# A change to a kernel

A Trainium2 kernel in raw Bass. Each change is traced through the code before it is run; then its result is given, and at the end why.

## The inputs

From the reference program:

~~~python
kernel_name = 'mk_decoder_postln_d2_seqx_r8_4a923c'
~~~

The reference program's inputs, by name, type and shape:

~~~text
x: float32 [16, 128, 128]
ctx_1024: float32 [16, 77, 128]
mask_1x1xSxS2_bk1: bool [1, 1, 128, 77]
L0_attn_in_proj_w: float32 [512, 128]
L0_attn_conv_w: float32 [256, 1, 4]
L0_attn_conv_b: float32 [256]
L0_attn_x_proj_w: float32 [40, 256]
L0_attn_dt_proj_w: float32 [256, 8]
L0_attn_dt_proj_b: float32 [256]
L0_attn_A_log: float32 [256, 16]
L0_attn_D: float32 [256]
L0_attn_out_proj_w: float32 [128, 256]
L0_attn_gate_w: float32 [8, 128]
L0_attn_w1: float32 [8, 512, 128]
L0_attn_w2: float32 [8, 128, 512]
L0_xattn_Wq: float32 [128, 128]
L0_xattn_bq: float32 [128]
L0_xattn_Wk: float32 [128, 128]
L0_xattn_bk: float32 [128]
L0_xattn_Wv: float32 [128, 128]
L0_xattn_bv: float32 [128]
L0_ffn_Wq: float32 [128, 128]
L0_ffn_bq: float32 [128]
L0_ffn_Wk: float32 [128, 128]
L0_ffn_bk: float32 [128]
L0_ffn_Wv: float32 [128, 128]
L0_ffn_bv: float32 [128]
L0_ffn_Wp: float32 [128, 128]
L0_ffn_bp: float32 [128]
L0_ffn_Wr: float32 [15, 128]
L0_ffn_br: float32 [15]
L0_ffn_Ws: float32 [2, 128]
L0_ffn_bs: float32 [2]
L0_ffn_temperature: float32 [16, 1, 1]
L0_ffn_query_embedding: float32 [16, 1, 8]
L1_attn_W_in: float32 [128, 512]
L1_attn_conv_w: float32 [4, 256]
L1_attn_conv_b: float32 [256]
L1_attn_W_x: float32 [256, 40]
L1_attn_W_dt: float32 [8, 256]
L1_attn_b_dt: float32 [256]
L1_attn_A_log: float32 [256, 16]
L1_attn_D: float32 [256]
L1_attn_W_out: float32 [256, 128]
L1_xattn_Wq: float32 [128, 128]
L1_xattn_bq: float32 [128]
L1_xattn_Wk: float32 [128, 128]
L1_xattn_bk: float32 [128]
L1_xattn_Wv: float32 [128, 128]
L1_xattn_bv: float32 [128]
L1_xattn_Wo: float32 [128, 128]
L1_xattn_bo: float32 [128]
L1_ffn_w_g: float32 [128, 8]
L1_ffn_c_fc: float32 [8, 128, 512]
L1_ffn_c_proj: float32 [8, 512, 128]
~~~

## The kernel

This version passes the check below. Parts that the changes do not touch are left out, as marked.

~~~python
from contextlib import ExitStack
import numpy as np
import concourse.bass as bass
from concourse import mybir
F32 = mybir.dt.float32
BF16 = mybir.dt.bfloat16
U32 = mybir.dt.uint32
U8 = mybir.dt.uint8
ALU = mybir.AluOpType
ACT = mybir.ActivationFunctionType
AX = mybir.AxisListType
B, L, D = 16, 128, 128
CTX = 77
SEQ = 4
TOK = SEQ * L
GROUPS = B // SEQ
DI, NS, RANK, CONV = 256, 16, 8, 4
HALF = DI // 128
HEADS, DH = 16, 8
EXPERTS, HID = 8, 512
SLICES = HID // 128
CAPACITY = 640
TILES = B
ROUTED, SHARED = 15, 2
VALUES_AT = 32
LOG_EXP = "natural_log_exp_and_others"
NEG = float(np.finfo(np.float32).min)
PARAMS = [
# ... lines 29 to 41 left out
COLUMN = {}
WIDTH = 0
# ... lines 44 to 47 left out
    def __init__(self, engine, semaphore, base=0):
        self.engine, self.semaphore, self.base, self.n = engine, semaphore, base, 0
# ... lines 50 to 53 left out
    def wait(self, n):
        self.engine.wait_ge(self.semaphore, self.base + n)
    def link(self, instruction):
        self.wait(self.mark(instruction))
DVE_LINKS = 113
DVE_LINKS_2 = 10
def decoder_kernel(nc, x_t, ctx_t, params, selectors, w_in, w_out, mask, out):
    with ExitStack() as ctx:
        def sb(name, shape, dt=F32):
            return ctx.enter_context(nc.sbuf_tensor(name, shape, dt))
        semaphores = {}
        def S(name):
            if name not in semaphores:
                semaphores[name] = ctx.enter_context(nc.semaphore(name))
            return semaphores[name]
        ps = ctx.enter_context(nc.psum_tensor("ps", [128, 8, 512], F32))
        pw = sb("pw", [128, WIDTH])
# ... lines 71 to 73 left out
        x_in = sb("x_in", [128, TOK])
        ctx_in = sb("ctx_in", [128, SEQ * CTX])
        xn = x1 = x3 = sb("odd_result", [128, TOK])
# ... lines 77 to 80 left out
        rs = sb("rs", [128, TOK])
# ... lines 82 to 133 left out
        def W(name):
            a, b = COLUMN[name]
            return pw[:, a:b]
# ... lines 137 to 144 left out
        def held(quad):
            at = 64 * (quad // 2)
            odd = quad % 2
            return (slice(at + 32 * odd, at + 32 * odd + 32), slice(at + 32 - 32 * odd, at + 64 - 32 * odd),
                    slice(odd * L, (odd + 1) * L))
        PHASE = {"x": 0, "f": 1, "r": 2}
        def seqs(ap, width=L):
            return ap.rearrange("p (s t) -> p s t", s=SEQ)
        ident = W("ident")
        idle = sb("idle", [128, 1])
        LN_EPS = sb("ln_eps", [128, 1])
        block = ctx.enter_context(nc.Block())
        B_BANK, C_BANK = (0, 6), (1, 7)
        NORMS = 7
        CENTRE, MEAN = [0] * NORMS + [7], [1] * NORMS + [6]
        @block.sync
        def _(sp):
            sp.dma_start(pw[:, :], params).then_inc(S("params_in"), 16)
            sp.dma_start(sel[:, :, :], selectors).then_inc(S("sel_in"), 16)
            sp.dma_start(mask8[:, :], mask).then_inc(S("mask_in"), 16)
            sp.dma_start(x_in[:, :], x_t[:, 0:TOK]).then_inc(S("x_in"), 16)
            sp.dma_start(ctx_in[:, :], ctx_t[:, 0:SEQ * CTX]).then_inc(S("ctx_in"), 16)
            with sp.Fori(1, GROUPS) as g:
                sp.wait_ge(S("x_used"), g)
                sp.dma_start(x_in[:, :], x_t[:, bass.ts(g, TOK)]).then_inc(S("x_in"), 16)
                sp.wait_ge(S("ctx_used"), g)
                sp.dma_start(ctx_in[:, :], ctx_t[:, bass.ts(g, SEQ * CTX)]).then_inc(S("ctx_in"), 16)
            sp.sem_inc(S("out_free"), 1)
            with sp.Fori(0, GROUPS) as g:
                sp.wait_ge(S("out_ready"), g + 1)
                sp.dma_start(out[:, bass.ts(g, TOK)], yout[:, :]).then_inc(S("stored"), 16)
                sp.wait_ge(S("stored"), g * 16 + 16)
                sp.sem_inc(S("out_free"), 1)
        @block.gpsimd
        def _(pool):
            for l in range(2):
                pool.dma_start(moe_in[:, l, :, :], w_in[:, l, :, :]).then_inc(S(f"moe_in{l}"), 16)
                pool.dma_start(moe_out[:, l, :, :, :], w_out[:, l, :, :, :]).then_inc(S(f"moe_in{l}"), 16)
            def head_rows(a, g):
                for j in range(SEQ):
                    nth = (g * 3 + PHASE[a]) * SEQ + j
                    now = slice(j * L, (j + 1) * L)
                    pool.wait_ge(S("sums_inverse"), nth + 1)
                    for quad in range(4):
                        top, bottom, cols = held(quad)
                        rows = slice(32 * quad, 32 * quad + 32)
                        ins = pool.tensor_tensor(hT[rows, now], heads[top, j % 2, cols], rec[rows, :], ALU.mult)
                    if a == "f":
                        ins.then_inc(S("head_done"), 1)
                        continue
                    ins.then_inc(S("head_over_sum"), 1)
                    pool.wait_ge(S("head_over_sum"), g * 2 * SEQ + (SEQ if a == "r" else 0) + j + 1)
                    if a == "x":
                        pool.tensor_tensor(res[:, now], hT[:, now], x1[:, now], ALU.add).then_inc(S("head_done"), 1)
                    else:
                        pool.tensor_tensor(hT[:, now], hT[:, now], keep_row[:, :],
                                           ALU.mult).then_inc(S("head_done"), 1)
            with pool.Fori(0, GROUPS) as g:
                for l in range(2):
                    turn = g * 2 + l
                    pool.wait_ge(S("dtu"), turn + 1)
                    for n in range(NS):
                        pool.wait_ge(S("b_copied"), turn * NS + n + 1)
                        if n >= 2:
                            pool.wait_ge(S("hc"), turn * NS + n - 1)
                        pool.tensor_tensor(hs[:, n % 2, :, :], dtu[:, :, :],
                                           b_sb[n % 2][:, :].unsqueeze(1).broadcast_to([128, HALF, TOK]),
                                           ALU.mult).then_inc(S("dbu"), 1)
                    for a in ("x", "f") if l == 0 else ("r",):
                        head_rows(a, g)
        @block.tensor
        def _(pe):
            def norm(i, g, src, gate):
                if i < NORMS:
                    nth, cth = g * NORMS + i, g * (NORMS - 2) + i - 2
                else:
                    nth, cth = g + GROUPS * NORMS, g + GROUPS * (NORMS - 2)
                if gate:
                    gate()
                if i >= 2:
                    pe.matmul(ps[:, CENTRE[i], :], W("center"), src, start=True, stop=True).then_inc(S("centred"), 1)
                pe.wait_ge(S("squared"), nth + 1)
                pe.matmul(ps[:, MEAN[i], :], W("mean"), sq[:, :], start=True, stop=True).then_inc(S("var"), 1)
            def mamba(l, g, src):
                turn = g * 2 + l
                for m in range(4):
                    pe.matmul(ps[:, m, :], W(f"in_w{l}")[:, m * 128:(m + 1) * 128], src,
                              start=True, stop=True).then_inc(S("proj"), 1)
                pe.wait_ge(S("u_ready"), turn * HALF + HALF)
                for bank, a, n in ((4, 0, RANK), (5, RANK, 2 * NS)):
                    for h in range(HALF):
                        mm = pe.matmul(ps[0:n, bank, :], W(f"x_w{l}")[:, h * 40 + a:h * 40 + a + n], u[:, h, :],
                                       start=(h == 0), stop=(h == HALF - 1))
                    mm.then_inc(S("xdbl"), 1)
                pe.wait_ge(S("dtl"), turn + 1)
                for h in range(HALF):
                    pe.matmul(ps[:, 6 + h, :], W(f"dt_w{l}")[0:RANK, h * 128:(h + 1) * 128], dtl[:, :],
                              start=True, stop=True).then_inc(S("dt_mm"), 1)
                pe.wait_ge(S("bc_split"), turn + 1)
                pe.wait_ge(S("z_silu"), turn * HALF + HALF)
                def add_up(n):
                    for h in range(HALF):
                        mm = pe.matmul(ps[:, 4 + h, :], ident, yacc[:, h, :] if n < 0 else hc[:, n % 2, h, :],
                                       start=(n < 0), stop=(n == NS - 1))
                    mm.then_inc(S("summed"), 1)
                def b_row(n):
                    if n >= 2:
                        pe.wait_ge(S("b_copied"), turn * NS + n - 1)
                    pe.matmul(ps[:, B_BANK[n % 2], :], sel[:, n, :], bcs[:, :], start=True,
                              stop=True).then_inc(S("b_row"), 1)
                def c_row(n):
                    if n >= 2:
                        pe.wait_ge(S("hc"), turn * NS + n - 1)
                    pe.matmul(ps[:, C_BANK[n % 2], :], sel[:, NS + n, :], bcs[:, :], start=True,
                              stop=True).then_inc(S("c_row"), 1)
                b_row(0)
                c_row(0)
                pe.wait_ge(S("seeded"), turn + 1)
                add_up(-1)
                pe.wait_ge(S("dtu"), turn + 1)
                b_row(1)
                c_row(1)
                b_row(2)
                for n in range(NS - 1):
                    if n + 3 < NS:
                        b_row(n + 3)
                    if n + 2 < NS:
                        c_row(n + 2)
                    else:
                        pe.wait_ge(S("hc"), turn * NS + n + 1)
                    add_up(n)
                pe.wait_ge(S("hc"), turn * NS + NS)
                add_up(NS - 1)
                pe.wait_ge(S("gated"), turn + 1)
                for h in range(HALF):
                    mm = pe.matmul(ps[:, 4, :], W(f"out_w{l}")[:, h * D:(h + 1) * D], yacc[:, h, :],
                                   start=(h == 0), stop=(h == HALF - 1))
                mm.then_inc(S("mamba_out"), 1)
            def experts(l, g, src, gates_ready, last=None):
# ... lines 284 to 291 left out
                def spread(e):
                    if e == 0:
                        pe.wait_ge(S("gates_split"), l * GROUPS + g + 1)
                    if e >= 2 or last is not None:
                        pe.wait_ge(S(f"gate_copied{l}"), g * EXPERTS + e - 1)
                    pe.matmul(ps[:, 4 + e % 2, :], sel[:, e, :], bcs[:, :], start=True,
                              stop=True).then_inc(S(f"gate_spread{l}"), 1)
                for i in range(EXPERTS * SLICES):
# ... lines 300 to 306 left out
                    if i == 2:
# ... lines 308 to 310 left out
                        mm.then_inc(S("gates_turned"), 1)
                    if i and f == 0:
                        spread(e - 1)
                    if last is not None and i == 6:
                        pe.matmul(ps[:, CENTRE[7], :], W("center"), res[:, :], start=True,
                                  stop=True).then_inc(S("centred"), 1)
                    if last is not None and i == 10:
                        pe.wait_ge(S("squared"), last + GROUPS * NORMS + 1)
                        pe.matmul(ps[:, MEAN[7], :], W("mean"), sq[:, :], start=True, stop=True).then_inc(S("var"), 1)
                spread(EXPERTS - 1)
                down(EXPERTS * SLICES - 1)
            def values(src, n, bank, w, rows):
                for j in range(SEQ):
                    mm = pe.matmul(ps[0:rows, bank, j * D:(j + 1) * D], src[:, j * rows:(j + 1) * rows], w,
                                   start=True, stop=True)
                mm.then_inc(S(n), 1)
            def attend(a, g, keys, halves):
# ... lines 328 to 335 left out
                def scores(k, part):
                    j, half = divmod(k, halves)
                    if k:
                        pe.wait_ge(S("scores_readr" if a == "r" else f"shifted{a}"), (g * steps + k - 1) * 2 + part + 1)
                    for local in range(part * 2 * per_bank, (part + 1) * 2 * per_bank):
                        quad, i = divmod(half * quads * 4 + local, 4)
# ... lines 342 to 370 left out
                for k in range(2):
                    for part in range(2):
                        scores(k, part)
                for b in range(len(blocks) + 2):
                    if b < len(blocks):
                        turn(b)
                    if b >= 2:
                        product(b - 2)
                    k, w = divmod(b, per_step)
                    if w >= 2 and k + 2 < steps:
                        scores(k + 2, w - 2)
            pe.wait_ge(S("params_in"), 16)
            pe.wait_ge(S("sel_in"), 16)
            pe.wait_ge(S("keep"), 1)
            pe.matmul(ps[:, 7, 0:L], keep[:, 0:1].to_broadcast([128, 128]), ident,
                      start=True, stop=True).then_inc(S("keep_spread"), 1)
            with pe.Fori(0, GROUPS) as g:
                norm(0, g, None, None)
                pe.wait_ge(S("n0"), g + 1)
                mamba(0, g, xn[:, :])
                norm(1, g, None, None)
                pe.wait_ge(S("n1"), g + 1)
                for j in range(SEQ):
                    mm = pe.matmul(ps[:, 6, j * EXPERTS:(j + 1) * EXPERTS], xm[:, j * L:(j + 1) * L], W("gate0"),
                                   start=True, stop=True)
                mm.then_inc(S("logits0"), 1)
                pe.wait_ge(S("moe_in0"), 32)
                experts(0, g, xm[:, :], lambda: pe.wait_ge(S("gates0"), g + 1))
                norm(2, g, res[:, :], lambda: pe.wait_ge(S("res2"), g + 1))
                pe.wait_ge(S("n2"), g + 1)
                pe.matmul(ps[:, 0, :], W("xq"), x1[:, :], start=True, stop=True).then_inc(S("q_mm_x"), 1)
# ... lines 402 to 408 left out
                attend("x", g, L + CTX, 2)
                norm(3, g, res[:, :], lambda: pe.wait_ge(S("head_done"), (g * 3 + 0) * SEQ + SEQ))
                pe.wait_ge(S("n3"), g + 1)
                pe.matmul(ps[:, 0, :], W("fq"), x2[:, :], start=True, stop=True).then_inc(S("q_mm_f"), 1)
# ... lines 413 to 426 left out
                                   start=True, stop=True)
                mm.then_inc(S("gates_f_spread"), 1)
                pe.wait_ge(S("gated_f"), g + 1)
                pe.matmul(ps[:, 4, :], W("fp"), qt[:, :], start=True, stop=True).then_inc(S("proj_f"), 1)
                norm(4, g, res[:, :], lambda: pe.wait_ge(S("res4"), g + 1))
                pe.wait_ge(S("n4"), g + 1)
                mamba(1, g, x3[:, :])
                norm(5, g, res[:, :], lambda: pe.wait_ge(S("res5"), g + 1))
                pe.wait_ge(S("n5"), g + 1)
                pe.matmul(ps[:, 0, :], W("rq"), x4[:, :], start=True, stop=True)
                pe.matmul(ps[:, 1, :], W("rqs"), x4[:, :], start=True, stop=True).then_inc(S("q_mm_r"), 1)
                pe.matmul(ps[:, 2, 0:SEQ * CTX], W("rk"), ctx_in[:, :], start=True, stop=True)
                pe.matmul(ps[:, 3, 0:SEQ * CTX], W("rks"), ctx_in[:, :], start=True, stop=True).then_inc(S("k_mm_r"), 1)
                values(ctx_in[:, :], "ctx_used", 4, W("rv"), CTX)
                pe.wait_ge(S("qkv_r"), g + 1)
                attend("r", g, CTX, 1)
                pe.wait_ge(S("head_done"), (g * 3 + 2) * SEQ + SEQ)
                pe.matmul(ps[:, 4, :], W("ro"), hT[:, :], start=True, stop=True).then_inc(S("proj_r"), 1)
                norm(6, g, res[:, :], lambda: pe.wait_ge(S("res6"), g + 1))
            pe.wait_ge(S("n6"), GROUPS)
            for t in range(TILES):
                mm = pe.matmul(ps[:, 6, t * EXPERTS:(t + 1) * EXPERTS], x5[:, t * L:(t + 1) * L], W("gate1"),
                               start=True, stop=True)
            mm.then_inc(S("logits1"), 1)
            pe.wait_ge(S("picked"), 1)
# ... lines 452 to 455 left out
            pe.wait_ge(S("ranked"), 1)
            gates1 = lambda g: (lambda: pe.wait_ge(S("gates1"), g + 1))
            experts(1, 0, x5[:, 0:TOK], gates1(0))
            with pe.Fori(1, GROUPS) as g:
                experts(1, g, x5[:, bass.ts(g, TOK)], gates1(g), last=g - 1)
            norm(7, GROUPS - 1, res[:, :], lambda: pe.wait_ge(S("res7"), GROUPS))
        @block.scalar
        def _(act):
            def norm(i, g, src, wait):
                if i < NORMS:
                    nth, cth = g * NORMS + i, g * (NORMS - 2) + i - 2
                else:
                    nth, cth = g + GROUPS * NORMS, g + GROUPS * (NORMS - 2)
                if i >= 2:
                    act.wait_ge(S("centred"), cth + 1)
                    src = ps[:, CENTRE[i], :]
                else:
                    wait()
                act.activation(sq[:, :], src, ACT.Square).then_inc(S("squared"), 1)
                if i < 2:
                    act.wait_ge(S("guarded"), g * 2 + i + 1)
                    act.activation(rs[:, :], rs[:, :], ACT.Ln).then_inc(S("log"), 1)
                    act.wait_ge(S("log"), nth + 1)
                    act.activation(rs[:, :], rs[:, :], ACT.Exp, scale=-0.5).then_inc(S("rsqrt"), 1)
                else:
                    root(i, nth)
            def root(i, nth):
                act.wait_ge(S("var"), nth + 1)
                act.activation(rs[:, :], ps[:, MEAN[i], :], ACT.Ln, bias=LN_EPS[:, 0:1]).then_inc(S("log"), 1)
                act.wait_ge(S("log"), nth + 1)
                act.activation(rs[:, :], rs[:, :], ACT.Exp, scale=-0.5).then_inc(S("rsqrt"), 1)
            def mamba(l, g):
                turn = g * 2 + l
                for m in range(HALF):
                    act.wait_ge(S("proj"), turn * 4 + m + 1)
                    act.activation(xp[:, m, :, CONV - 1:], seqs(ps[:, m, :]), ACT.Copy).then_inc(S("x_padded"), 1)
                for m in range(HALF):
                    act.wait_ge(S("proj"), turn * 4 + HALF + m + 1)
                    act.activation(sz[:, m, :], ps[:, HALF + m, :], ACT.Silu).then_inc(S("z_silu"), 1)
                for m in range(HALF):
                    act.wait_ge(S("conv"), turn * HALF + m + 1)
                    act.activation(u[:, m, :], cv[:, m, :], ACT.Silu,
                                   bias=W(f"conv_b{l}")[:, m:m + 1]).then_inc(S("u_ready"), 1)
                act.preload_act_table_set(LOG_EXP)
                act.wait_ge(S("xdbl"), turn * 2 + 1)
                act.activation(dtl[:, :], ps[0:RANK, 4, :], ACT.Copy).then_inc(S("dtl"), 1)
                act.wait_ge(S("u_ready"), turn * HALF + HALF)
                for m in range(HALF):
                    ins = act.activation(yacc[:, m, :], u[:, m, :], ACT.Copy, scale=W(f"d{l}")[:, m:m + 1])
                ins.then_inc(S("seeded"), 1)
                for m in range(HALF):
                    act.wait_ge(S("dt_mm"), turn * HALF + m + 1)
                    ins = act.activation(ab[:, m, :], ps[:, 6 + m, :], ACT.Abs, bias=W(f"dt_b{l}")[:, m:m + 1])
                ins.then_inc(S("abs_z"), 1)
                act.wait_ge(S("abs_z"), turn + 1)
                act.activation(ab, ab, ACT.Exp, scale=-1.0).then_inc(S("exp_z"), 1)
                act.preload_act_table_set("natural_log")
                act.wait_ge(S("one_plus"), turn + 1)
                act.activation(lb, u1, ACT.Ln).then_inc(S("ln_z"), 1)
                act.preload_act_table_set(LOG_EXP)
                act.wait_ge(S("delta"), turn + 1)
                def copy_b(n):
                    act.wait_ge(S("b_row"), turn * NS + n + 1)
                    if n >= 2:
                        act.wait_ge(S("dbu"), turn * NS + n - 1)
                    act.activation(b_sb[n % 2][:, :], ps[:, B_BANK[n % 2], :], ACT.Copy).then_inc(S("b_copied"), 1)
                copy_b(0)
                for n in range(NS):
                    if n + 1 < NS:
                        copy_b(n + 1)
                    if n >= 2:
                        act.wait_ge(S("scan"), turn * NS + n - 1)
                    for m in range(HALF):
                        ins = act.activation(dA[:, n % 2, m, :, 1:], seqs(dl[:, m, :])[:, :, 1:], ACT.Exp,
                                             scale=a_neg[:, l, m, n:n + 1])
                    ins.then_inc(S("decay"), 1)
            def experts(l, g, last=None):
                def copy_gates(e):
                    act.wait_ge(S(f"gate_spread{l}"), g * EXPERTS + e + 1)
                    if e >= 2 or last is not None:
                        act.wait_ge(S(f"weighted{l}"), g * EXPERTS + e - 1)
                    act.activation(gate_sb[:, e % 2, :], ps[:, 4 + e % 2, :],
                                   ACT.Copy).then_inc(S(f"gate_copied{l}"), 1)
                for i in range(EXPERTS * SLICES):
                    e, f = divmod(i, SLICES)
                    act.wait_ge(S(f"up{l}"), g * 32 + i + 1)
                    if i >= 4 or last is not None:
                        act.wait_ge(S(f"down{l}"), g * 32 + i - 3)
                    act.activation(gelu[:, i % 4, :], ps[:, i % 2, :], ACT.Gelu).then_inc(S(f"gelu{l}"), 1)
                    if i > 1 and f == 1:
                        copy_gates(e - 1)
                    if last is not None and i == 8:
                        act.wait_ge(S("centred"), last + GROUPS * (NORMS - 2) + 1)
                        act.activation(sq[:, :], ps[:, CENTRE[7], :], ACT.Square).then_inc(S("squared"), 1)
                    if last is not None and i == 12:
                        root(7, last + GROUPS * NORMS)
                copy_gates(EXPERTS - 1)
                act.preload_act_table_set(LOG_EXP)
            def attend(a, g, keys, halves, scale):
                steps = SEQ * halves
                per = 4 // halves
                parts = {"x": (L, CTX), "f": (L,), "r": (CTX,)}[a]
                blocks = [(k, rows) for k in range(steps) for q in range(per) for rows in parts]
                per_step = per * len(parts)
                base = g * steps * per_step
                def exps(k, part):
                    act.wait_ge(S(f"shifted{a}"), (g * steps + k) * 2 + part + 1)
                    s = pr[:, k % 2, part * 2 * per * keys:(part + 1) * 2 * per * keys]
                    act.activation(s, s, ACT.Exp, scale=scale).then_inc(S(f"probs{a}"), 1)
                exps(0, 0)
                exps(0, 1)
                for b in range(len(blocks) + 2):
                    if b < len(blocks):
                        rows = blocks[b][1]
                        act.wait_ge(S(f"turn{a}"), base + b + 1)
                        if b >= 3:
                            act.wait_ge(S(f"product{a}"), base + b - 2)
                        act.activation(pt[0:rows, b % 3, :, :],
                                       ps[0:rows, 4 + b % 3, :].rearrange("p (a b) -> p a b", a=4),
                                       ACT.Copy).then_inc(S(f"turned{a}"), 1)
                    k, w = divmod(b, per_step)
                    if w == 1 and k % halves == 0 and k:
                        j = k // halves - 1
                        act.wait_ge(S(f"product{a}"), base + k * per_step)
                        if j >= 2:
                            act.wait_ge(S("head_done"), (g * 3 + PHASE[a]) * SEQ + j - 1)
                        act.activation(heads[:, j % 2, :], ps[:, 7, 0:2 * L], ACT.Copy).then_inc(S("heads"), 1)
                    if w == (3 if k < steps else 1) and k % halves == 0 and k:
                        j = k // halves - 1
                        nth = (g * 3 + PHASE[a]) * SEQ + j
                        act.wait_ge(S("heads"), nth + 1)
                        if j:
                            act.wait_ge(S("sums_inverse"), nth)
                        for quad in range(4):
                            top, bottom, cols = held(quad)
                            ins = act.activation(den[32 * quad:32 * quad + 32, :], heads[bottom, j % 2, cols], ACT.Copy)
                        ins.then_inc(S("sums"), 1)
                    if w in (1, 2) and k + 1 < steps:
                        exps(k + 1, w - 1)
            act.preload_act_table_set(LOG_EXP)
            act.wait_ge(S("params_in"), 16)
            for l in range(2):
                act.activation(a_neg[:, l, :, :].rearrange("p h n -> p (h n)"), W(f"a_log{l}"), ACT.Exp).then_inc(S("a_exp"), 1)
            act.activation(tmp[:, 0:1], W("temp"), ACT.Abs).then_inc(S("temp"), 1)
            act.wait_ge(S("temp"), 1)
            act.activation(tmp[:, 1:2], tmp[:, 0:1], ACT.Exp, scale=-1.0).then_inc(S("temp"), 1)
            act.wait_ge(S("temp"), 2)
            act.activation(tmp[:, 2:3], tmp[:, 1:2], ACT.Ln, bias=W("ones")[:, 0:1]).then_inc(S("temp"), 1)
            act.wait_ge(S("vector_setup"), 1)
            with act.Fori(0, GROUPS) as g:
                act.wait_ge(S("x_in"), g * 16 + 16)
                norm(0, g, x_in[:, :], lambda: None)
                mamba(0, g)
                norm(1, g, res[:, :], lambda: act.wait_ge(S("res1"), g + 1))
                act.wait_ge(S("gate_shift"), g + 1)
                act.activation(rl[:, 0:SEQ, 0:8], rl[:, 0:SEQ, 0:8], ACT.Exp).then_inc(S("gate_exp"), 1)
                experts(0, g)
                norm(2, g, None, None)
                act.wait_ge(S("q_mm_x"), g + 1)
                for i in range(4):
                    act.activation(qm[:, i, :], ps[:, 0, :], ACT.Identity, bias=bqm[:, i:i + 1],
                                   scale=W("head_mask")[:, i:i + 1]).then_inc(S("q_masked_x"), 1)
                attend("x", g, L + CTX, 2, DH ** -0.5)
                norm(3, g, None, None)
                act.wait_ge(S("q_mm_f"), g + 1)
                act.activation(qf[:, :], ps[:, 0, :], ACT.Identity, bias=W("fbq")).then_inc(S("q_biased"), 1)
                act.activation(sq[:, :], ps[:, 0, :], ACT.Square, bias=W("fbq")).then_inc(S("q_squared"), 1)
                act.wait_ge(S("q_norm"), g + 1)
                act.activation(rs[:, :], ps[:, 2, :], ACT.Ln).then_inc(S("q_log"), 1)
                act.wait_ge(S("q_log"), g + 1)
                act.activation(rs[:, :], rs[:, :], ACT.Exp, scale=-0.5).then_inc(S("q_rsqrt"), 1)
                attend("f", g, L, 1, DH ** -0.5)
                act.wait_ge(S("f_shift"), g + 1)
                act.activation(rl[:, 0:SEQ, :], rl[:, 0:SEQ, :], ACT.Exp).then_inc(S("f_exp"), 1)
                norm(4, g, None, None)
                mamba(1, g)
                norm(5, g, None, None)
                attend("r", g, CTX, 1, 1.0)
                norm(6, g, None, None)
            act.wait_ge(S("pick_shift"), 1)
            act.activation(r1[:, :], r1[:, :], ACT.Exp).then_inc(S("pick_exp"), 1)
            experts(1, 0)
            with act.Fori(1, GROUPS) as g:
                experts(1, g, last=g - 1)
            norm(7, GROUPS - 1, None, None)
        @block.vector
        def _(dve):
            def norm(i, g, src, dst, ready):
                if i < NORMS:
                    nth, cth = g * NORMS + i, g * (NORMS - 2) + i - 2
                else:
                    nth, cth = g + GROUPS * NORMS, g + GROUPS * (NORMS - 2)
                if i < 2:
                    dve.wait_ge(S("var"), nth + 1)
                    dve.tensor_scalar(rs[:, :], ps[:, MEAN[i], :], 1e-24 / D, None, ALU.max).then_inc(S("guarded"), 1)
                else:
                    src = ps[:, CENTRE[i], :]
                dve.wait_ge(S("rsqrt"), nth + 1)
                dve.tensor_tensor(dst, src, rs[:, :], ALU.mult).then_inc(S(ready), 1)
            def split(rows, bank, c):
                src, hi, r = ps[0:rows, bank, :], bc_hi[0:rows, :], bc_r[0:rows, :]
                first = c.mark(dve.tensor_copy(hi, src))
                dve.tensor_copy(bcs[0:rows, :], src)
                c.wait(first)
                c.link(dve.tensor_tensor(r, src, hi, ALU.subtract))
                second = c.mark(dve.tensor_copy(hi, r))
                dve.tensor_copy(bcs[32:32 + rows, :], r)
                c.wait(second)
                return dve.tensor_tensor(bcs[64:64 + rows, :], r, hi, ALU.subtract)
            def mamba(l, g, c):
                turn = g * 2 + l
                w = W(f"conv_w{l}")
                last = [None, None]
                for tap in range(CONV):
                    for m in range(HALF):
                        src = xp[:, m, :, tap:tap + L]
                        dst = seqs(cv[:, m, :])
                        coef = w[:, m * CONV + tap:m * CONV + tap + 1]
                        if tap == 0:
                            dve.wait_ge(S("x_padded"), turn * HALF + m + 1)
                            last[m] = c.mark(dve.tensor_scalar(dst, src, coef, None, ALU.mult))
                            continue
                        c.wait(last[m])
                        ins = dve.scalar_tensor_tensor(dst, src, coef, dst, ALU.mult, ALU.add)
                        if tap < CONV - 1:
                            last[m] = c.mark(ins)
                        else:
                            ins.then_inc(S("conv"), 1)
                dve.wait_ge(S("xdbl"), turn * 2 + 2)
                split(2 * NS, 5, c).then_inc(S("bc_split"), 1)
                dve.wait_ge(S("abs_z"), turn + 1)
                for m in range(HALF):
                    c.mark(dve.tensor_scalar(rb[:, m, :], ps[:, 6 + m, :], W(f"dt_b{l}")[:, m:m + 1], 0.0,
                                                         ALU.add, ALU.max))
                dve.wait_ge(S("exp_z"), turn + 1)
                dve.tensor_scalar(u1, ab, 1.0, None, ALU.add).then_inc(S("one_plus"), 1)
                dve.wait_ge(S("one_plus"), turn + 1)
                c.link(dve.scalar_tensor_tensor(ab, u1, -1.0, ab, ALU.add, ALU.subtract))
                c.link(dve.tensor_tensor(rb, rb, ab, ALU.subtract))
                dve.wait_ge(S("ln_z"), turn + 1)
                dve.tensor_tensor(dl[:, :, :], rb, lb, ALU.add).then_inc(S("delta"), 1)
                dve.wait_ge(S("delta"), turn + 1)
                dve.wait_ge(S("u_ready"), turn * HALF + HALF)
                dve.tensor_tensor(dtu[:, :, :], dl[:, :, :], u[:, :, :], ALU.mult).then_inc(S("dtu"), 1)
                for n in range(NS):
                    dve.wait_ge(S("dbu"), turn * NS + n + 1)
                    dve.wait_ge(S("decay"), turn * NS + n + 1)
                    states = hs[:, n % 2, :, :].rearrange("p h t -> p (h t)")
                    dve.tensor_tensor_scan(states, dA[:, n % 2, :, :, :].rearrange("p h s t -> p (h s t)"),
                                           states, 0.0, ALU.mult, ALU.add).then_inc(S("scan"), 1)
                    dve.wait_ge(S("scan"), turn * NS + n + 1)
                    dve.wait_ge(S("c_row"), turn * NS + n + 1)
                    if n >= 2:
                        dve.wait_ge(S("summed"), turn * (NS + 1) + n)
                    b = C_BANK[n % 2]
                    dve.tensor_tensor(hc[:, n % 2, :, :], hs[:, n % 2, :, :],
                                      ps[:, b:b + 1, :].broadcast_to([128, HALF, TOK]), ALU.mult).then_inc(S("hc"), 1)
                dve.wait_ge(S("summed"), (turn + 1) * (NS + 1))
                dve.wait_ge(S("z_silu"), turn * HALF + HALF)
                dve.tensor_tensor(yacc[:, :, :], ps[:, 4:6, :], sz[:, :, :], ALU.mult).then_inc(S("gated"), 1)
            def experts(l, g, c, first, last=None):
                dve.wait_ge(S("gates_turned"), l * GROUPS + g + 1)
                split(EXPERTS, 6, c).then_inc(S("gates_split"), 1)
                for e in range(EXPERTS):
                    if last is not None and e == 0:
                        dve.wait_ge(S("centred"), last + GROUPS * (NORMS - 2) + 1)
                    if last is not None and e == 3:
                        last_norm(last)
                    dve.wait_ge(S(f"down{l}"), g * 32 + e * SLICES + SLICES)
                    dve.wait_ge(S(f"gate_copied{l}"), g * EXPERTS + e + 1)
                    dve.tensor_tensor(weighted, ps[:, 2 + e % 2, :], gate_sb[:, e % 2, :],
                                      ALU.mult).then_inc(S(f"weighted{l}"), 1)
                    dve.wait_ge(S(f"weighted{l}"), g * EXPERTS + e + 1)
                    ins = dve.tensor_tensor(res[:, :], weighted, first if e == 0 else res[:, :], ALU.add)
                    if e < EXPERTS - 1:
                        c.link(ins)
                    else:
                        ins.then_inc(S("res2" if l == 0 else "res7"), 1)
            def attend(a, g, keys, halves, c):
                steps = SEQ * halves
                per = 4 // halves
                width = 512 // per
                per_step = 4
                def shift(k, part):
                    nth = (g * steps + k) * 2 + part
                    n = 2 * per * keys
                    at = part * n
                    s = pr[:, k % 2, at:at + n].rearrange("p (q i t) -> p q i t", q=2, i=per)
                    s3 = pr[:, k % 2, at:at + n].rearrange("p (h t) -> p h t", t=keys)
                    src = ps[:, 2 * part:2 * part + 2, :].rearrange("p q (i t) -> p q i t", i=per)[:, :, :, 0:keys]
                    top = mx[:, part * 2 * per:(part + 1) * 2 * per]
                    dve.wait_ge(S(f"scores{a}"), nth + 1)
                    if k >= 2:
                        dve.wait_ge(S(f"turn{a}"), (g * steps + k - 2) * per_step + (part + 1) * per_step // 2)
                    if a == "r":
                        dve.tensor_tensor(s, src, mneg[:, :].unsqueeze(1).unsqueeze(1).broadcast_to([128, 2, per, keys]),
                                          ALU.add).then_inc(S(f"scores_read{a}"), 1)
                        dve.wait_ge(S(f"scores_read{a}"), nth + 1)
                        c.link(dve.tensor_reduce(top, s3, AX.X, ALU.max))
                        dve.tensor_tensor(s3, s3, top.unsqueeze(2).broadcast_to([128, 2 * per, keys]),
                                          ALU.subtract).then_inc(S(f"shifted{a}"), 1)
                    else:
                        c.link(dve.tensor_reduce(top.rearrange("p (q i) -> p q i", q=2), src, AX.X, ALU.max))
                        dve.tensor_tensor(s, src, top.rearrange("p (q i) -> p q i", q=2).unsqueeze(3)
                                          .broadcast_to([128, 2, per, keys]),
                                          ALU.subtract).then_inc(S(f"shifted{a}"), 1)
                for k in range(steps):
                    shift(k, 0)
                    shift(k, 1)
                    if k > halves and (k - 1) % halves == 0:
                        inverse(a, g, (k - 1) // halves - 1)
                for j in range((steps - 2) // halves, SEQ):
                    inverse(a, g, j)
            def inverse(a, g, j):
                nth = (g * 3 + PHASE[a]) * SEQ + j
                dve.wait_ge(S("sums"), nth + 1)
                if j:
                    dve.wait_ge(S("head_done"), nth)
                dve.reciprocal(rec[:, :], den[:, :]).then_inc(S("sums_inverse"), 1)
            def top_two(tiles, c, values):
                dve.memset(idle[:, :], 0.0)
                for t in range(tiles):
                    m = c.mark(dve.max(v8[:, t, :], values[:, t, :]))
                c.wait(m)
                dve.memset(idle[:, :], 0.0)
# ... lines 781 to 795 left out
            dve.wait_ge(S("temp"), 3)
            c.link(dve.tensor_scalar(tmp[:, 3:4], W("temp"), 0.0, tmp[:, 2:3], ALU.max, ALU.add))
            dve.tensor_scalar(spm[:, :], W("head_mask"), tmp[:, 3:4], None, ALU.mult)
            dve.wait_ge(S("mask_in"), 16)
            c.link(dve.tensor_copy(mneg[:, :], mask8[:, :]))
            c.link(dve.tensor_reduce(keep[:, :], mneg[:, :], AX.X, ALU.min))
            dve.tensor_scalar(keep[:, :], keep[:, :], -1.0, 1.0, ALU.mult, ALU.add).then_inc(S("keep"), 1)
            dve.wait_ge(S("keep_spread"), 1)
            dve.tensor_copy(keep_row[:, :], ps[:, 7, 0:L])
            dve.tensor_scalar(mneg[:, :], mneg[:, :], NEG, None, ALU.mult).then_inc(S("vector_setup"), 1)
            dve.wait_ge(S("vector_setup"), 1)
            with dve.Fori(0, GROUPS) as g:
                c = Chain(dve, S("dve_order"), g * DVE_LINKS)
                norm(0, g, x_in[:, :], xn[:, :], "n0")
                mamba(0, g, c)
                dve.wait_ge(S("mamba_out"), g * 2 + 1)
                dve.tensor_tensor(res[:, :], ps[:, 4, :], xn[:, :], ALU.add).then_inc(S("res1"), 1)
                norm(1, g, res[:, :], xm[:, :], "n1")
                dve.wait_ge(S("logits0"), g + 1)
                lg = rl[:, 0:SEQ, 0:EXPERTS]
                src = ps[:, 6, 0:SEQ * EXPERTS].rearrange("p (s e) -> p s e", s=SEQ)
                c.link(dve.tensor_reduce(r1[:, 0:SEQ], src, AX.X, ALU.max))
                dve.tensor_tensor(lg, src, r1[:, 0:SEQ].unsqueeze(2).broadcast_to([128, SEQ, EXPERTS]),
                                  ALU.subtract).then_inc(S("gate_shift"), 1)
                dve.wait_ge(S("gate_exp"), g + 1)
# ... lines 821 to 835 left out
                dve.tensor_tensor(gt[:, :, :], gt[:, :, :], t8[:, 0:SEQ, :], ALU.add).then_inc(S("gates0"), 1)
                dve.tensor_scalar(qf[:, :], x_in[:, :], 2.0, None, ALU.mult).then_inc(S("x_used"), 1)
                dve.wait_ge(S("x_used"), g + 1)
                experts(0, g, c, qf[:, :])
                norm(2, g, None, x1[:, :], "n2")
# ... lines 841 to 843 left out
                dve.tensor_scalar(kt[:, :, L:L + CTX], ps[:, 2, 0:SEQ * CTX].rearrange("p (s t) -> p s t", s=SEQ),
                                  W("xbk"), None, ALU.add)
                def value(bank, rows, n, bias):
                    b = W(bias)[0:rows, :].rearrange("p (h d) -> p h d", d=DH)
                    for j in range(SEQ):
# ... lines 849 to 903 left out
                dve.wait_ge(S("mamba_out"), g * 2 + 2)
                dve.tensor_tensor(res[:, :], ps[:, 4, :], x3[:, :], ALU.add).then_inc(S("res5"), 1)
                norm(5, g, None, x4[:, :], "n5")
                def rope(bank, n, bias, biass, a, b, dst):
                    src = ps[:, bank, 0:SEQ * n].rearrange("p (s t) -> p s t", s=SEQ)
                    swapped = ps[:, bank + 1, 0:SEQ * n].rearrange("p (s t) -> p s t", s=SEQ)
                    sin = W("rope_sin")[:, 0:n].unsqueeze(1).broadcast_to([128, SEQ, n])
                    cos = W("rope_cos")[:, 0:n].unsqueeze(1).broadcast_to([128, SEQ, n])
                    c.mark(dve.scalar_tensor_tensor(a, src, W(bias), sin, ALU.add, ALU.mult))
                    c.link(dve.scalar_tensor_tensor(b, swapped, W(biass), cos, ALU.add, ALU.mult))
                    c.link(dve.tensor_tensor(dst, a, b, ALU.subtract))
# ... lines 915 to 919 left out
                ka = qt[:, 0:SEQ * CTX].rearrange("p (s t) -> p s t", s=SEQ)
                kb = sq[:, 0:SEQ * CTX].rearrange("p (s t) -> p s t", s=SEQ)
                rope(2, CTX, "rbk", "rbks", ka, kb, kt[:, :, 0:CTX])
                dve.wait_ge(S("ctx_used"), g + 1)
                value(4, CTX, 1, "rbv").then_inc(S("qkv_r"), 1)
                attend("r", g, CTX, 1, c)
                dve.wait_ge(S("proj_r"), g + 1)
                dve.scalar_tensor_tensor(res[:, :], ps[:, 4, :], W("rbo"), x4[:, :], ALU.add,
                                         ALU.add).then_inc(S("res6"), 1)
                norm(6, g, None, x5[:, bass.ts(g, TOK)], "n6")
                dve.wait_ge(S("n6"), g + 1)
                assert c.n == DVE_LINKS, c.n
            c = Chain(dve, S("dve_rank"))
# ... lines 933 to 957 left out
            def last_norm(g):
                dve.wait_ge(S("out_free"), g + 1)
                norm(7, g, None, yout[:, :], "out_ready")
# ... lines 961 to 972 left out
_ORDER = ["x_t", "ctx_t", "params", "selectors", "w_in", "w_out", "mask"]
# ... lines 974 to 996 left out
def kernel(**inputs):
# ... lines 998 to 1050 left out
    args = [nc.dram_tensor(n, arrays[n].shape, _mybir.dt.from_np(arrays[n].dtype), kind="ExternalInput").ap()
            for n in _ORDER]
    args.append(nc.dram_tensor("out", (D, B * L), F32, kind="ExternalOutput").ap())
# ... lines 1054 to 1057 left out
~~~

## The check

Each version is built for the chip and then run in the instruction-level simulator with its race detector on. The run must end, and the outputs must be finite and agree with the reference within bounds. A version can fail by a data race, a semaphore race, a deadlock, NaN or inf, wrong values, a read of memory that it has not written, or a refusal by the build. The simulator fills memory that was never written with NaN and refuses most reads of bytes that still belong to an earlier tile. The race detector takes semaphore waits and drains, with what follows from them, as order. Queue order serves between TensorE's matmuls and transposes, except in the row-tile case below; on another engine it does not order a compute instruction's write after an earlier compute instruction's read, whatever the distance. It also counts as data races, when nothing orders them, two engines on one PSUM bank and 32-partition quadrant, reads included; two matmuls from different row tiles of one tiling mode into one bank and quadrant; and two Pool instructions in which different Q7 cores both read or both write the same 16 partitions, the cores being counted from each operand's start partition. A wait on an engine's compute instruction covers its earlier compute instructions. Most reads of SBUF or PSUM bytes last written under another tensor's name are refused, padding included.

## Change 1, to the kernel above

~~~diff
--- before.py
+++ after.py
@@ -156,7 +156,16 @@
         block = ctx.enter_context(nc.Block())
         B_BANK, C_BANK = (0, 6), (1, 7)
         NORMS = 7
-        CENTRE, MEAN = [0] * NORMS + [7], [1] * NORMS + [6]
+        CENTRE, MEAN = [0] * 6 + [7] * 2, [1] * 6 + [6] * 2
+        FIRST = None
+        def norms_before(i, g):
+            if i == 0:
+                return 0 if g is FIRST else g * NORMS - 1
+            return g * NORMS + (i if i < 6 else NORMS) if i < 7 else GROUPS * NORMS + 1 + g
+        def centred_before(i, g):
+            return g * (NORMS - 2) + i - 2 if i < 7 else GROUPS * (NORMS - 2) + g
+        def guarded_before(i, g):
+            return 0 if g is FIRST else g * 2 + i
         @block.sync
         def _(sp):
             sp.dma_start(pw[:, :], params).then_inc(S("params_in"), 16)
@@ -169,6 +178,8 @@
                 sp.dma_start(x_in[:, :], x_t[:, bass.ts(g, TOK)]).then_inc(S("x_in"), 16)
                 sp.wait_ge(S("ctx_used"), g)
                 sp.dma_start(ctx_in[:, :], ctx_t[:, bass.ts(g, SEQ * CTX)]).then_inc(S("ctx_in"), 16)
+            sp.wait_ge(S("x_used"), GROUPS)
+            sp.dma_start(x_in[:, :], x_t[:, 0:TOK]).then_inc(S("x_in"), 16)
             sp.sem_inc(S("out_free"), 1)
             with sp.Fori(0, GROUPS) as g:
                 sp.wait_ge(S("out_ready"), g + 1)
@@ -215,21 +226,19 @@
         @block.tensor
         def _(pe):
             def norm(i, g, src, gate):
-                if i < NORMS:
-                    nth, cth = g * NORMS + i, g * (NORMS - 2) + i - 2
-                else:
-                    nth, cth = g + GROUPS * NORMS, g + GROUPS * (NORMS - 2)
+                nth = norms_before(i, g)
                 if gate:
                     gate()
                 if i >= 2:
                     pe.matmul(ps[:, CENTRE[i], :], W("center"), src, start=True, stop=True).then_inc(S("centred"), 1)
                 pe.wait_ge(S("squared"), nth + 1)
                 pe.matmul(ps[:, MEAN[i], :], W("mean"), sq[:, :], start=True, stop=True).then_inc(S("var"), 1)
-            def mamba(l, g, src):
-                turn = g * 2 + l
+            def project(l, src):
                 for m in range(4):
                     pe.matmul(ps[:, m, :], W(f"in_w{l}")[:, m * 128:(m + 1) * 128], src,
                               start=True, stop=True).then_inc(S("proj"), 1)
+            def mamba(l, g):
+                turn = g * 2 + l
                 pe.wait_ge(S("u_ready"), turn * HALF + HALF)
                 for bank, a, n in ((4, 0, RANK), (5, RANK, 2 * NS)):
                     for h in range(HALF):
@@ -315,7 +324,7 @@
                         pe.matmul(ps[:, CENTRE[7], :], W("center"), res[:, :], start=True,
                                   stop=True).then_inc(S("centred"), 1)
                     if last is not None and i == 10:
-                        pe.wait_ge(S("squared"), last + GROUPS * NORMS + 1)
+                        pe.wait_ge(S("squared"), norms_before(7, last) + 1)
                         pe.matmul(ps[:, MEAN[7], :], W("mean"), sq[:, :], start=True, stop=True).then_inc(S("var"), 1)
                 spread(EXPERTS - 1)
                 down(EXPERTS * SLICES - 1)
@@ -384,10 +393,11 @@
             pe.wait_ge(S("keep"), 1)
             pe.matmul(ps[:, 7, 0:L], keep[:, 0:1].to_broadcast([128, 128]), ident,
                       start=True, stop=True).then_inc(S("keep_spread"), 1)
+            norm(0, FIRST, None, None)
+            pe.wait_ge(S("n0"), 1)
+            project(0, xn[:, :])
             with pe.Fori(0, GROUPS) as g:
-                norm(0, g, None, None)
-                pe.wait_ge(S("n0"), g + 1)
-                mamba(0, g, xn[:, :])
+                mamba(0, g)
                 norm(1, g, None, None)
                 pe.wait_ge(S("n1"), g + 1)
                 for j in range(SEQ):
@@ -430,7 +440,8 @@
                 pe.matmul(ps[:, 4, :], W("fp"), qt[:, :], start=True, stop=True).then_inc(S("proj_f"), 1)
                 norm(4, g, res[:, :], lambda: pe.wait_ge(S("res4"), g + 1))
                 pe.wait_ge(S("n4"), g + 1)
-                mamba(1, g, x3[:, :])
+                project(1, x3[:, :])
+                mamba(1, g)
                 norm(5, g, res[:, :], lambda: pe.wait_ge(S("res5"), g + 1))
                 pe.wait_ge(S("n5"), g + 1)
                 pe.matmul(ps[:, 0, :], W("rq"), x4[:, :], start=True, stop=True)
@@ -440,8 +451,12 @@
                 values(ctx_in[:, :], "ctx_used", 4, W("rv"), CTX)
                 pe.wait_ge(S("qkv_r"), g + 1)
                 attend("r", g, CTX, 1)
+                pe.wait_ge(S("scores_readr"), g * SEQ * 2 + SEQ * 2)
+                norm(0, g + 1, None, None)
                 pe.wait_ge(S("head_done"), (g * 3 + 2) * SEQ + SEQ)
                 pe.matmul(ps[:, 4, :], W("ro"), hT[:, :], start=True, stop=True).then_inc(S("proj_r"), 1)
+                pe.wait_ge(S("n0"), g + 2)
+                project(0, xn[:, :])
                 norm(6, g, res[:, :], lambda: pe.wait_ge(S("res6"), g + 1))
             pe.wait_ge(S("n6"), GROUPS)
             for t in range(TILES):
@@ -462,26 +477,22 @@
         @block.scalar
         def _(act):
             def norm(i, g, src, wait):
-                if i < NORMS:
-                    nth, cth = g * NORMS + i, g * (NORMS - 2) + i - 2
-                else:
-                    nth, cth = g + GROUPS * NORMS, g + GROUPS * (NORMS - 2)
                 if i >= 2:
-                    act.wait_ge(S("centred"), cth + 1)
+                    act.wait_ge(S("centred"), centred_before(i, g) + 1)
                     src = ps[:, CENTRE[i], :]
                 else:
                     wait()
                 act.activation(sq[:, :], src, ACT.Square).then_inc(S("squared"), 1)
+                if i:
+                    root(i, g)
+            def root(i, g):
+                nth = norms_before(i, g)
                 if i < 2:
-                    act.wait_ge(S("guarded"), g * 2 + i + 1)
+                    act.wait_ge(S("guarded"), guarded_before(i, g) + 1)
                     act.activation(rs[:, :], rs[:, :], ACT.Ln).then_inc(S("log"), 1)
-                    act.wait_ge(S("log"), nth + 1)
-                    act.activation(rs[:, :], rs[:, :], ACT.Exp, scale=-0.5).then_inc(S("rsqrt"), 1)
                 else:
-                    root(i, nth)
-            def root(i, nth):
-                act.wait_ge(S("var"), nth + 1)
-                act.activation(rs[:, :], ps[:, MEAN[i], :], ACT.Ln, bias=LN_EPS[:, 0:1]).then_inc(S("log"), 1)
+                    act.wait_ge(S("var"), nth + 1)
+                    act.activation(rs[:, :], ps[:, MEAN[i], :], ACT.Ln, bias=LN_EPS[:, 0:1]).then_inc(S("log"), 1)
                 act.wait_ge(S("log"), nth + 1)
                 act.activation(rs[:, :], rs[:, :], ACT.Exp, scale=-0.5).then_inc(S("rsqrt"), 1)
             def mamba(l, g):
@@ -545,10 +556,10 @@
                     if i > 1 and f == 1:
                         copy_gates(e - 1)
                     if last is not None and i == 8:
-                        act.wait_ge(S("centred"), last + GROUPS * (NORMS - 2) + 1)
+                        act.wait_ge(S("centred"), centred_before(7, last) + 1)
                         act.activation(sq[:, :], ps[:, CENTRE[7], :], ACT.Square).then_inc(S("squared"), 1)
                     if last is not None and i == 12:
-                        root(7, last + GROUPS * NORMS)
+                        root(7, last)
                 copy_gates(EXPERTS - 1)
                 act.preload_act_table_set(LOG_EXP)
             def attend(a, g, keys, halves, scale):
@@ -592,6 +603,8 @@
                         ins.then_inc(S("sums"), 1)
                     if w in (1, 2) and k + 1 < steps:
                         exps(k + 1, w - 1)
+                    if a == "r" and b == len(blocks) - 3:
+                        norm(0, g + 1, x_in[:, :], lambda: act.wait_ge(S("x_in"), g * 16 + 32))
             act.preload_act_table_set(LOG_EXP)
             act.wait_ge(S("params_in"), 16)
             for l in range(2):
@@ -602,9 +615,9 @@
             act.wait_ge(S("temp"), 2)
             act.activation(tmp[:, 2:3], tmp[:, 1:2], ACT.Ln, bias=W("ones")[:, 0:1]).then_inc(S("temp"), 1)
             act.wait_ge(S("vector_setup"), 1)
+            norm(0, FIRST, x_in[:, :], lambda: act.wait_ge(S("x_in"), 16))
+            root(0, FIRST)
             with act.Fori(0, GROUPS) as g:
-                act.wait_ge(S("x_in"), g * 16 + 16)
-                norm(0, g, x_in[:, :], lambda: None)
                 mamba(0, g)
                 norm(1, g, res[:, :], lambda: act.wait_ge(S("res1"), g + 1))
                 act.wait_ge(S("gate_shift"), g + 1)
@@ -631,6 +644,7 @@
                 mamba(1, g)
                 norm(5, g, None, None)
                 attend("r", g, CTX, 1, 1.0)
+                root(0, g + 1)
                 norm(6, g, None, None)
             act.wait_ge(S("pick_shift"), 1)
             act.activation(r1[:, :], r1[:, :], ACT.Exp).then_inc(S("pick_exp"), 1)
@@ -640,15 +654,14 @@
             norm(7, GROUPS - 1, None, None)
         @block.vector
         def _(dve):
+            def guard(i, g):
+                dve.wait_ge(S("var"), norms_before(i, g) + 1)
+                dve.tensor_scalar(rs[:, :], ps[:, MEAN[i], :], 1e-24 / D, None, ALU.max).then_inc(S("guarded"), 1)
             def norm(i, g, src, dst, ready):
-                if i < NORMS:
-                    nth, cth = g * NORMS + i, g * (NORMS - 2) + i - 2
-                else:
-                    nth, cth = g + GROUPS * NORMS, g + GROUPS * (NORMS - 2)
-                if i < 2:
-                    dve.wait_ge(S("var"), nth + 1)
-                    dve.tensor_scalar(rs[:, :], ps[:, MEAN[i], :], 1e-24 / D, None, ALU.max).then_inc(S("guarded"), 1)
-                else:
+                nth = norms_before(i, g)
+                if i == 1:
+                    guard(i, g)
+                if i >= 2:
                     src = ps[:, CENTRE[i], :]
                 dve.wait_ge(S("rsqrt"), nth + 1)
                 dve.tensor_tensor(dst, src, rs[:, :], ALU.mult).then_inc(S(ready), 1)
@@ -718,7 +731,7 @@
                 split(EXPERTS, 6, c).then_inc(S("gates_split"), 1)
                 for e in range(EXPERTS):
                     if last is not None and e == 0:
-                        dve.wait_ge(S("centred"), last + GROUPS * (NORMS - 2) + 1)
+                        dve.wait_ge(S("centred"), centred_before(7, last) + 1)
                     if last is not None and e == 3:
                         last_norm(last)
                     dve.wait_ge(S(f"down{l}"), g * 32 + e * SLICES + SLICES)
@@ -765,6 +778,8 @@
                     if k > halves and (k - 1) % halves == 0:
                         inverse(a, g, (k - 1) // halves - 1)
                 for j in range((steps - 2) // halves, SEQ):
+                    if a == "r" and j == SEQ - 1:
+                        guard(0, g + 1)
                     inverse(a, g, j)
             def inverse(a, g, j):
                 nth = (g * 3 + PHASE[a]) * SEQ + j
@@ -804,9 +819,10 @@
             dve.tensor_copy(keep_row[:, :], ps[:, 7, 0:L])
             dve.tensor_scalar(mneg[:, :], mneg[:, :], NEG, None, ALU.mult).then_inc(S("vector_setup"), 1)
             dve.wait_ge(S("vector_setup"), 1)
+            guard(0, FIRST)
+            norm(0, FIRST, x_in[:, :], xn[:, :], "n0")
             with dve.Fori(0, GROUPS) as g:
                 c = Chain(dve, S("dve_order"), g * DVE_LINKS)
-                norm(0, g, x_in[:, :], xn[:, :], "n0")
                 mamba(0, g, c)
                 dve.wait_ge(S("mamba_out"), g * 2 + 1)
                 dve.tensor_tensor(res[:, :], ps[:, 4, :], xn[:, :], ALU.add).then_inc(S("res1"), 1)
@@ -923,6 +939,7 @@
                 dve.wait_ge(S("ctx_used"), g + 1)
                 value(4, CTX, 1, "rbv").then_inc(S("qkv_r"), 1)
                 attend("r", g, CTX, 1, c)
+                norm(0, g + 1, x_in[:, :], xn[:, :], "n0")
                 dve.wait_ge(S("proj_r"), g + 1)
                 dve.scalar_tensor_tensor(res[:, :], ps[:, 4, :], W("rbo"), x4[:, :], ALU.add,
                                          ALU.add).then_inc(S("res6"), 1)
~~~

### Trace

1. Hunks in diff order.
- Constants: `CENTRE`/`MEAN` move norm 6 to banks 7/6. `norms_before`, `centred_before`, `guarded_before` and `FIRST` are added.
- SP: a fifth `x_in` load after `x_used` reaches 4.
- PE: new counts; `mamba` is split into `project` (banks 0-3, `proj`) and the rest. Norm 0 and `project(0)` run before the loop, then for g+1 after `attend("r")`.
- ACT: `root` takes (i, g). Norm 0's Square moves into attend r at b = 13, and its root after attend.
- DVE: `guard` is split out and placed before `inverse(3)` in attend r; norm 0 for g+1 comes before `res6`.

2. Do the shared norm counts match the new order? Execution order is FIRST, then per group norms 1, 2, 3, 4, 5, 0(g+1), 6. FIRST gives 0. At g=0, norms 1..5 give 1..5, norm 0(1) gives 1*7-1 = 6, and norm 6 gives 7. At g=1, norm 1 gives 8, norm 0(2) gives 13, norm 6 gives 14. At g=3, norm 1 gives 22, norm 0(4) gives 27, norm 6 gives 28. Norm 7 gives 29..32, and `squared` ends at 33. These indices serve `squared`, `var`, `log` and `rsqrt`, each raised once per norm on its engine in that order. The q norm has its own semaphores.

3. `centred`: norms 2..6 give 5g..5g+4, norm 7 gives 20+g, and their order is unchanged. `guarded`: FIRST 0, norm 1 of g is 2g+1, norm 0(g+1) is 2g+2; at g=3 these are 7 and 8. Each is contiguous.

4. `proj`: FIRST makes 1..4, `project(1)` in g=0 makes 5..8, `project(0)` at its end makes 9..12. ACT in turn 2 waits from 2*4+1 = 9. The last `project(0)` makes 33..36, which nobody waits for; banks 0-3 are simply overwritten later by PE. `n0`: PE waits 1, then g+2 = 2..5, and DVE raises exactly five.

5. `x_in`: five loads give 16..80. ACT waits 16, then 16g+32: 32, 48, 64, 80. Load g+1 is issued after `x_used` >= g+1. That DVE increment follows the `rsqrt` wait of the current norm 0, itself behind ACT's wait on the previous load and its Square. So no two loads overlap on the semaphore, and all readers are finished before the overwrite. The final load waits for `x_used` 4, raised in group 3 well before attend r. Group g+1's later `qf` read needs the same data, and the next load waits for it. Closed.

6. Does attend r deadlock? There are 4 steps and 16 blocks, so ACT's Square sits at b = 13, after `heads` for j=2. Its `x_in` wait depends only on SP, whose preceding `ctx_used` wait is for the earlier group. ACT then copies blocks 14 and 15 and emits `sums` for j=2 at b=15, needing the inverse of j=1, which DVE did at k=3. DVE does `inverse(2)` and then `guard`, waiting for `var`. PE reaches that matmul after its attend. By the printed ACT code, blocks 14 and 15 and `heads` j=3 need no inverse beyond j=2, done before `guard`. PE's products, partly left out, are changed nowhere. After `var`, DVE takes `inverse(3)`, Pool raises the last `head_done`, and PE does `ro`. DVE norm 0 needs ACT `root(0)`, which follows ACT's attend and needs `guarded`, already raised. PE then sees `n0`. No cycle.

7. PSUM bank 1 at the early mean matmul: scores lived in banks 0-3. PE waits `scores_readr` for 8g+8, all eight PSUM readings of the group; in the r branch the reduce and subtract use `s3` in SBUF. `project(0)` overwrites bank 1 after `n0`, which follows `guard`'s read through `guarded` and `rsqrt`. Banks 0, 2 and 3 are covered by `scores_readr`.

8. Norm 6 in banks 7 and 6: did ACT finish reading `heads` and turned blocks? The gate `res6` follows `proj_r`, which follows the last `head_done`, hence `sums_inverse`, `sums` and `heads`. The `heads` copy comes after all 16 `turned` copies on ACT, and a wait on a compute instruction covers its engine's earlier compute instructions.

9. Removed order: formerly `proj` of the next group came after `n6`. Now ACT can enter `mamba(0)` while DVE's norm 6 multiply runs. That multiply reads bank 7 and `rs` and writes `x5`; ACT reads banks 0-3 and writes `xp` and `sz`. ACT waited `centred` for norm 6, behind `res6`, so every earlier DVE access is covered. PE's `dt` matmuls into banks 6/7 wait `u_ready`, reached through `conv`, which follows DVE's multiply and its `n6` wait. After group 3, PE waits `n6` = 4 before using bank 6.

10. `sq`: Square at b=13 overwrites norm 5's squares and rope's `kb`. Norm 5's PE read is behind `var`; the rope reads precede `shiftedr`, which ACT has waited for. PE's read for norm 0 precedes norm 6's `centred`, so the next Square is ordered. `rs`: `guard` writes after norm 5's read, with `c.link` waits between on DVE. Norm 6's Ln writes `rs` after `centred`, hence after `res6`, which covers norm 0's read. `sq` and `rs` could be hit if a left-out declaration views them for attend's buffers; no printed line does so.

11. `xn` is `x3`, `odd_result`. Is it live when DVE writes g+1? Its uses are `project(1)` and the `res5` add. `mamba_out` covers PE, and later DVE self-waits cover the add. Pool reads `x1` only for a == "x", and those results were waited for. `res6` adds `x4`. The next `res1` reads `xn` intact. In the last group a finite junk `xn` is made from group 0's reload.

12. Build: `DVE_LINKS` counts only `mark` calls; moved `guard` and norm 0 make none, so 113 holds. New operands keep their old engines and memories. `g is FIRST` is false for loop values, and `g + 1` forms ordinary expressions. PE never needs `centred_before`, since its own `centred` order is positional.

13. Weighing: no fault follows from a printed line. The riskiest access is the early mean matmul into bank 1, closed by `pe.wait_ge(S("scores_readr"), g * SEQ * 2 + SEQ * 2)`. Next is the early `sq`/`rs` use beside left-out declarations. The forecast is a pass.

Verdict before the run: it passes the check (chance of passing: 83 in 100).

### Result

The version passed the check.

## Why change 1 passed

A near version deadlocked:

~~~text
DeadlockException: Deadlock detected!
simulate(): machine quiescent with 15 timeline(s) still parked — deadlock:
  Core 0: DVE waits for PE, PE waits for ACT, ACT waits for DVE.
  The program has branches, so an instruction said to be still to come may never run.
  Core 0: DVE is stuck at I-5505 (TensorScalarPtr, kernel.py:658): var (Sem122) is 6 and must be >= 8. PE I-587 (Matmult, kernel.py:234) adds 1 on each pass of its loop, and PE is stuck in that loop at I-2175; 8 more instructions would add to it.
  Core 0: PE is stuck at I-2175 (Matmult, kernel.py:234): squared (Sem121) is 7 and must be >= 8. ACT I-2838 (Activation, kernel.py:484) adds 1 on e
~~~

From that version to this one:

~~~diff
--- before.py
+++ after.py
@@ -158,12 +158,13 @@
         NORMS = 7
         CENTRE, MEAN = [0] * 6 + [7] * 2, [1] * 6 + [6] * 2
+        FIRST = None
         def norms_before(i, g):
             if i == 0:
-                return g * NORMS
+                return 0 if g is FIRST else g * NORMS - 1
             return g * NORMS + (i if i < 6 else NORMS) if i < 7 else GROUPS * NORMS + 1 + g
         def centred_before(i, g):
             return g * (NORMS - 2) + i - 2 if i < 7 else GROUPS * (NORMS - 2) + g
         def guarded_before(i, g):
-            return g * 2 + i
+            return 0 if g is FIRST else g * 2 + i
         @block.sync
         def _(sp):
@@ -393,5 +394,5 @@
             pe.matmul(ps[:, 7, 0:L], keep[:, 0:1].to_broadcast([128, 128]), ident,
                       start=True, stop=True).then_inc(S("keep_spread"), 1)
-            norm(0, 0, None, None)
+            norm(0, FIRST, None, None)
             pe.wait_ge(S("n0"), 1)
             project(0, xn[:, :])
@@ -615,6 +616,6 @@
             act.activation(tmp[:, 2:3], tmp[:, 1:2], ACT.Ln, bias=W("ones")[:, 0:1]).then_inc(S("temp"), 1)
             act.wait_ge(S("vector_setup"), 1)
-            norm(0, 0, x_in[:, :], lambda: act.wait_ge(S("x_in"), 16))
-            root(0, 0)
+            norm(0, FIRST, x_in[:, :], lambda: act.wait_ge(S("x_in"), 16))
+            root(0, FIRST)
             with act.Fori(0, GROUPS) as g:
                 mamba(0, g)
@@ -819,6 +820,6 @@
             dve.tensor_scalar(mneg[:, :], mneg[:, :], NEG, None, ALU.mult).then_inc(S("vector_setup"), 1)
             dve.wait_ge(S("vector_setup"), 1)
-            guard(0, 0)
-            norm(0, 0, x_in[:, :], xn[:, :], "n0")
+            guard(0, FIRST)
+            norm(0, FIRST, x_in[:, :], xn[:, :], "n0")
             with dve.Fori(0, GROUPS) as g:
                 c = Chain(dve, S("dve_order"), g * DVE_LINKS)
~~~

The easiest place to break was the shared norm count. The change moves norm 0 of group g+1 ahead of norm 6 of group g, so `squared`, `var`, `log` and `rsqrt` must be indexed in that new order.

The line that keeps this right is `return 0 if g is FIRST else g * NORMS - 1`. At g=0, norms 0 to 5 take counts 0 to 5, norm 0 of group 1 takes 7*1-1 = 6, and norm 6 takes 7.

The near version returned `g * NORMS`, so norm 0 of group 1 took 7 and its waits on these four semaphores asked for 8. Its message shows this: DVE in `guard` has `var` at 6 and needs 8, and PE's mean matmul has `squared` at 7 and needs 8. Seven Squares had run, and the eighth is norm 6's, which comes later on ACT. ACT's own place is cut off in the message. Likely it is `root(0, g + 1)`, waiting for `guarded` 3, which DVE's stuck `guard` would raise.

`FIRST` is needed because the run before the loop has no norm 6 behind it. With plain 0 the new formula gives -1, and a wait for 0 orders nothing (not run). The rule, that a wait can be met only by increments issued ahead of everything blocked on it, comes from the code and the message.

On a chip. No chip run of this version is shown, and a pass in the simulator leaves that open.

The trace in hindsight. The forecast was right. Step 2 decided it: it listed the execution order and recounted 6 for norm 0 of group 1 and 7 for norm 6, the very pair that the near version confused. Steps 3 to 6 recount correctly too, among them `guarded` 7 and 8 at g=3, `x_in` up to 80, and the Square at b=13 of 16 blocks.

Step 13 ranks the bank 1 matmul as the riskiest access; the near run shows the count to be the place that broke.

Step 6 relied on partly left-out PE products, step 10 on left-out declarations, which might view `sq` or `rs`, and step 12 on the left-out `mark`. The pass settles these doubts for the simulator only.

To carry over. When one use of a shared semaphore is moved ahead of another across a loop boundary, list the increments in the new execution order and recount every wait, with the peeled first pass counted separately.
